# A change to a kernel

A Trainium2 kernel in raw Bass. Each change is traced through the code before it is run; then its result is given, and at the end why.

## The inputs

From the reference program:

~~~python
kernel_name = 'mk_audio_tower_d1_tok_audfeat1024_r4_a3ce44'
~~~

The reference program's inputs, by name, type and shape:

~~~text
x: float32 [64, 2, 4096]
L0_tok_W_embed: float32 [32, 2, 7]
L0_tok_b_embed: float32 [32]
L0_tok_W_proj: float32 [128, 512, 1]
L0_tok_b_proj: float32 [128]
L0_attn_W_in: float32 [256, 1024]
L0_attn_conv_w: float32 [512, 1, 4]
L0_attn_conv_b: float32 [512]
L0_attn_W_xproj: float32 [512, 33]
L0_attn_w_dt: float32 [512]
L0_attn_b_dt: float32 [512]
L0_attn_A_log: float32 [512, 16]
L0_attn_D_param: float32 [512]
L0_attn_W_out: float32 [512, 256]
L0_ffn_w_gate: float32 [256, 8]
L0_ffn_wi: float32 [8, 256, 512]
L0_ffn_wg: float32 [8, 256, 512]
L0_ffn_wo: float32 [8, 512, 256]
~~~

## The kernel

This version passes the check below. Parts that the changes do not touch are left out, as marked.

~~~python
from contextlib import ExitStack
import concourse.bass as bass
from concourse import mybir
ALU = mybir.AluOpType
ACT = mybir.ActivationFunctionType
AX_X = mybir.AxisListType.X
F32 = mybir.dt.float32
BF16 = mybir.dt.bfloat16
I32 = mybir.dt.int32
U32 = mybir.dt.uint32
P = 128
def audio_tower(nc, x, W_embed, b_embed, W_proj, b_proj, W_in, conv_w, conv_b, W_xproj, w_dt, b_dt, A_log,
                D_param, W_out, w_gate, wi, wg, wo, out):
    B, CI, L = x.shape
# ... lines 15 to 17 left out
    DS = W_proj.shape[1] // CM
    C = L // DS
# ... lines 20 to 22 left out
    NCH = DI // P
    NK = C // P
    S = A_log.shape[1]
    TAPS = conv_w.shape[2]
    R = 2 * S + 1
    E = w_gate.shape[1]
    H = wi.shape[2]
    NH = H // P
    GB = 4
    GT = GB * T
# ... lines 33 to 36 left out
    ROW = C + 2
# ... lines 38 to 40 left out
    MW = 2 * NK * H + NH * C
# ... lines 42 to 46 left out
    assert T == P and GT == 512 and C == 256 and NCH == 4 and G % 2 == 0 and S == 16 and H == 512
    rows_dram = nc.dram_tensor("expert_rows", [E * REG + P, ROW], F32).ap()
    ssm_dram = nc.dram_tensor("ssm_rows", [G, R, GT], F32).ap()
    h_dram = nc.dram_tensor("h_saved_rows", [G, P, GB * C], F32).ap()
    with ExitStack() as ctx:
        def sb(name, shape, dt=F32):
            return ctx.enter_context(nc.sbuf_tensor(name, shape, dt))
        def sem(name):
            return ctx.enter_context(nc.semaphore(name))
# ... lines 56 to 59 left out
        w_out_sb = sb("w_out_sb", [P, NCH, C])
# ... lines 61 to 68 left out
        wdt = sb("wdt", [P, NCH])
        bdt = sb("bdt", [P, NCH])
# ... lines 71 to 73 left out
        key_w = sb("key_w", [P, GB, E])
# ... lines 75 to 85 left out
        assert X_AT + 2 * SCN == E * MW
        w_moe = arena[:, :].rearrange("p (e m) -> p e m", e=E)
        delta = sb("delta", [P, NCH, GT])
        soft = sb("soft", [P, NCH, GT])
# ... lines 90 to 95 left out
        draw = sb("draw", [P, GT])
        ssm_sb = sb("ssm_sb", [R, GT])
        hnew = sb("hnew", [P, GB, C])
        hres = sb("hres", [P, GB, C])
        xw = sb("xw", [P, GB, NK, KX])
        xn = sb("xn", [P, GB, C])
        xnt = sb("xnt", [P, NK, GT])
        h2 = sb("h2", [P, GB, C])
        xt = [hres[0:KX, 2 * m:2 * m + 2, :].rearrange("p b c -> p (b c)") for m in range(2)]
        row = sb("row", [P, GB, ROW])
        xn2t = xn[:, :, :].rearrange("p (k b) c -> p k (b c)", k=NK)
        stat = sb("stat", [P, 2, GB, 6])
        mv = sb("mv", [P, 2, GB, 2])
        veps = sb("veps", [P, 2, GB])
        rstd = sb("rstd", [P, 2, GB])
        negm = sb("negm", [P, 2, GB])
        shift = sb("shift", [P, 2, GB])
        lmax = sb("lmax", [P, GB])
# ... lines 114 to 122 stand in the diff
        e_last = z[0:1, 1, 0:KX]
        bp_row = z[0:1, 2, 0:T]
        wp_sb = z[:, 3, :]
        wpt = u[:, 0, :].rearrange("p (j t) -> p j t", j=NJ)
        ne = sb("ne", [1, E])
        ebase = sb("ebase", [P, E])
        jlim = sb("jlim", [1, TOKENS // P])
        tile_no = sb("tile_no", [1, NT])
        cmp1 = z[0:1, 0, 0:E * (TOKENS // P)].rearrange("p (e j) -> p e j", e=E)
# ... lines 132 to 136 left out
        e_of, t_of, r_of, b_of = (hnew[0:1, i, 0:NT] for i in range(4))
# ... lines 138 to 142 left out
        xgt = [xnt[:, i, 0:C] for i in range(2)]
        sg = [xn2t[:, i, :] for i in range(2)]
        act = [z[:, 2 + i, :] for i in range(2)]
        actt = [z[:, i, :] for i in range(2)]
        yt = [hres[:, i, :] for i in range(2)]
        tok_id = [sb(f"tok_id{i}", [P, 1], U32) for i in range(XB)]
        tok_w = [sb(f"tok_w{i}", [P, 1]) for i in range(XB)]
        psum = ctx.enter_context(nc.psum_tensor("psum", [P, 8, 512], F32))
        dA = [psum[:, 2 * i:2 * i + 2, :] for i in range(2)]
        yacc = [psum[:, 4, :], psum[:, 7, :]]
        bank_a, bank_b = psum[:, 5, :], psum[:, 6, :]
# ... lines 154 to 160 stand in the diff
        py = [psum[:, 4, 0:C], psum[:, 5, 0:C]]
        px, pt = psum[:, 6, :], psum[:, 7, :]
        s_emb = sem("s_emb")
        s_par = sem("s_par")
        s_wts = sem("s_wts")
        s_win = sem("s_win")
        s_band0 = sem("s_band0")
        s_const = sem("s_const")
        s_ctmp = sem("s_ctmp")
        s_zero = sem("s_zero")
# ... lines 171 to 185 left out
        stat1 = sem("stat1")
        stat2 = sem("stat2")
# ... lines 188 to 207 left out
        abs_ready = sem("abs_ready")
# ... lines 209 to 217 left out
        skip_done = sem("skip_done")
        sum_done = sem("sum_done")
        gate_done = sem("gate_done")
        o_full = sem("o_full")
        h2_ready = sem("h2_ready")
        h2_stored = sem("h2_stored")
        row_ready = sem("row_ready")
        t_full = sem("t_full")
        xn2t_ready = sem("xn2t_ready")
# ... lines 227 to 232 stand in the diff
        scattered = sem("scattered")
        second_set = sem("second_set")
        first_set = sem("first_set")
        tok_step = sem("tok_step")
        dv = sem("dv")
        padded = sem("padded")
        w_loaded = sem("w_loaded")
        tab_ready = sem("tab_ready")
        pad_ready = sem("pad_ready")
# ... lines 242 to 247 left out
        silu_ready = sem("silu_ready")
        act_ready = sem("act_ready")
        at_full = sem("at_full")
        actt_ready = sem("actt_ready")
        y_full = sem("y_full")
        y_ready = sem("y_ready")
        added = sem("added")
        N_EMB = 2 + DS + SPC
        N_PAR = 6
# ... lines 257 to 263 stand in the diff
        passed = {name: sem(f"passed_{name}") for name in ("pe", "dve", "pool", "sp", "act")}
        def apart(eng, name):
            eng.sem_inc(passed[name], 1)
        def steps(eng, step, tail):
            step(0, 0, True, True, True, False)
            step(1, 1, False, True, True, False)
            with eng.Fori(2, G - 3, 2) as g:
                step(g, 0, False, False, True, False)
                step(g + 1, 1, False, False, True, False)
# ... lines 273 to 275 left out
        def load_windows(eng, g, batches):
            for b in batches:
                def win(first_row, rows_, cut, width):
                    at0 = first_row * DS - PAD + cut
                    src = x[bass.ds(g * GB + b, 1), :, at0:at0 + width]
                    return bass.AP(tensor=src.tensor, offset=src.offset,
# ... lines 282 to 291 left out
        def _(sp):
# ... lines 293 to 304 left out
            def load_x(g):
                ahead(sp, tx_full, 2 * g)
                apart(sp, "sp")
                load_windows(sp, g, range(GB))
            def save_h(g):
                sp.wait_ge(emb_free, 2 * (g + 1))
                apart(sp, "sp")
                sp.dma_start(h_dram[bass.ds(g, 1), :, :].rearrange("a p c -> (a p) c"),
                             hnew[:, :, :].rearrange("p b c -> p (b c)")).then_inc(h_saved, 16)
            def load_hres(g, saves):
                sp.wait_ge(emb_full, 2 * saves)
                apart(sp, "sp")
                sp.wait_ge(h_saved, 16 * saves)
                apart(sp, "sp")
                sp.dma_start(hres[:, :, :].rearrange("p b c -> p (b c)"),
                             h_dram[bass.ds(g, 1), :, :].rearrange("a p c -> (a p) c")).then_inc(hres_loaded, 16)
            def store_h2(g):
                sp.wait_ge(h2_ready, 2 * g + 2)
                apart(sp, "sp")
                sp.dma_start(out[bass.ds(g * GB, GB), :, :].rearrange("b o l -> o b l"), h2[:, :, :])\
                    .then_inc(h2_stored, 16)
            def spread(dst, g, first, count):
                src = ssm_dram[bass.ds(g, 1), first:first + count, :]
                return sp.dma_start(dst, bass.AP(tensor=src.tensor, offset=src.offset, ap=[[0, P], [1, count * GT]]))
            def share_ssm(g):
                sp.wait_ge(ssm_done, g + 1)
                apart(sp, "sp")
# ... lines 332 to 334 left out
                apart(sp, "sp")
                ahead(sp, relu_ready, NCH * g)
                apart(sp, "sp")
                spread(draw[:, :], g, 0, 1).then_inc(draw_loaded, 16)
                for q in range(NQ):
                    ahead(sp, dbx_ready, UN * (g - 1) + UN - NQ + q + 1)
                    apart(sp, "sp")
                    spread(flat(b_rep[:, q * QN:(q + 1) * QN, :]), g, 1 + q * QN, QN).then_inc(b_loaded[q], 16)
                    ahead(sp, hc_ready, HU * (g - 1) + HU - HC + 2 * q + 2)
                    apart(sp, "sp")
# ... lines 345 to 354 left out
            def step(g, par, first, second, more, last):
                if not first:
                    load_hres(g - 1, min(g + 2, G) if isinstance(g, int) else g + 2)
                if more:
                    load_x(g + 2)
                if not first:
# ... lines 361 to 363 left out
                if more:
# ... lines 365 to 395 left out
            def load_tile(i, k, first):
                if not first:
# ... lines 398 to 409 left out
        def _(pool):
# ... lines 411 to 418 left out
            for dst, src in ((cb, conv_b), (wdt, w_dt), (bdt, b_dt), (dpar, D_param)):
                pool.dma_start(dst[:, :], src.rearrange("(c p) -> p c", p=P), allow_slow_non_contiguous=True)\
# ... lines 421 to 425 left out
            pool.iota(key_w[:, :, :], pattern=[[0, GB], [-1, E]], base=E, channel_multiplier=0,
# ... lines 427 to 437 left out
            def rsqrt(g, which, ready, done):
                pool.wait_ge(ready, g + 1)
                apart(pool, "pool")
                pool.tensor_scalar(veps[:, which, :], mv[:, which, :, 1], EPS, 1.0, ALU.add, ALU.mult)\
                    .then_inc(pow_step[which], 1)
                pool.tensor_scalar(negm[:, which, :], mv[:, which, :, 0], -1.0, 1.0, ALU.mult, ALU.mult)\
                    .then_inc(pow_step[which], 1)
                pool.wait_ge(pow_step[which], 3 * g + 2)
                apart(pool, "pool")
                pool.tensor_tensor(rstd[:, which, :], veps[:, which, :], half[:, :], ALU.pow)\
                    .then_inc(pow_step[which], 1)
                pool.wait_ge(pow_step[which], 3 * g + 3)
                apart(pool, "pool")
                pool.tensor_tensor(shift[:, which, :], negm[:, which, :], rstd[:, which, :], ALU.mult)\
                    .then_inc(done, 1)
            def add_delta(g, c):
# ... lines 454 to 456 left out
                pool.tensor_tensor(delta[:, c, :], delta[:, c, :], soft[:, c, :], ALU.add).then_inc(delta_ready, 1)
            def make_u(g, par, c):
                pool.wait_ge(delta_ready, NCH * g + c + 1)
                ahead(pool, dbx_ready, UN * (g - 1) + NQ * (c + 1))
                pool.tensor_tensor(u[:, c, :], delta[:, c, :], xc[par][:, c, :], ALU.mult).then_inc(u_ready, 1)
            def make_dbx(g, k):
# ... lines 463 to 465 left out
                if c == 0:
                    pool.wait_ge(b_loaded[q], 16 * (g + 1))
                ahead(pool, scan_done, HU * g + 2 * k - 2)
                rep = u[:, c, :].rearrange("p (a t) -> p a t", a=1).broadcast_to([P, QN, GT])
                pool.tensor_tensor(dBx[k % 2], rep, b_rep[:, q * QN:(q + 1) * QN, :], ALU.mult).then_inc(dbx_ready, 1)
            def first_row(g):
                pool.wait_ge(slot_ready, g + 1)
                apart(pool, "pool")
                pool.wait_ge(row_ready, g + 1)
# ... lines 475 to 481 stand in the diff
                pool.tensor_scalar(tokf[:, :], tokf[:, :], float(GT), 1.0, ALU.add, ALU.mult)
# ... lines 483 to 490 stand in the diff
                    apart(pool, "pool")
                for b in (b0, b0 + 1):
                    pool.indirect_dma_start(
                        out=rows_dram[:, :], out_offset=bass.IndirectOffsetOnAxis(ap=slot[:, k, b:b + 1], axis=0),
                        in_=row[:, b, :], in_offset=None).then_inc(scattered, 16)
            def step(g, par, first, second, more, last):
                add_delta(g, 0)
                make_u(g, par, 0)
                for k in range(UN):
                    make_dbx(g, k)
                    if k in (0, 1, 4):
                        c = {0: 1, 1: 2, 4: 3}[k]
                        add_delta(g, c)
                        make_u(g, par, c)
                    if not second:
                        if k == 0:
                            second_row(g - 2)
                        if k in (1, 2):
                            scatter(g - 2, 1, 2 * (k - 1))
# ... lines 510 to 521 stand in the diff
                scatter(g - 1, 1, 2)
                rsqrt(g, 1, stat2, pow2)
                first_row(g)
                scatter(g, 0, 0)
                scatter(g, 0, 2)
                second_row(g)
                scatter(g, 1, 0)
                scatter(g, 1, 2)
            pool.wait_ge(s_const, 9)
            rsqrt(0, 0, stat1, pow1)
            steps(pool, step, tail)
            pool.wait_ge(h2_stored, 16 * G)
            def add_tile(i, k, first):
                pool.wait_ge(y_ready, i + 1)
                if not first:
                    pool.wait_ge(added, 16 * i)
                apart(pool, "pool")
                pool.indirect_dma_start(
                    out=out.rearrange("b o l -> (b o) l"),
                    out_offset=bass.IndirectOffsetOnAxis(ap=tok_id[k][:, 0:1], axis=0), in_=yt[k % 2],
                    in_offset=None, bounds_check=TOKENS - 1, oob_is_err=False, compute_op=ALU.add).then_inc(added, 16)
# ... lines 543 to 548 left out
        def _(actq):
# ... lines 550 to 554 left out
            actq.activation(w_eff[:, :], bank_b[0:KX, 0:T], ACT.Copy).then_inc(s_weffc, 1)
            def evac_xt(g, m):
                actq.wait_ge(tx_full, 2 * g + m + 1)
                if m == 0:
                    ahead(actq, h2_ready, 2 * (g - 2))
                nc.scalar.activation(xt[m], bank_a[0:KX, :], ACT.Copy).then_inc(tx_free, 1)
            def evac_h(g, m):
                actq.wait_ge(emb_full, 2 * g + m + 1)
                if m == 0:
                    ahead(actq, h_saved, 16 * g)
                dst = hnew[:, 2 * m:2 * m + 2, :].rearrange("p b c -> p (b c)")
                nc.scalar.activation(dst, bank_a, ACT.Copy).then_inc(emb_free, 1)
            def norm1(g):
                actq.wait_ge(pow1, g + 1)
                ahead(actq, xnt_full, NK * g)
                ahead(actq, l_full, g - 2)
                for b in range(GB):
                    last = nc.scalar.activation(xn[:, b, :], hnew[:, b, :], ACT.Identity, scale=rstd[:, 0, b:b + 1],
                                                bias=shift[:, 0, b:b + 1])
# ... lines 574 to 577 left out
            def evac_xi(g, c, bank=bank_a):
                actq.wait_ge(xi_full, NCH * g + c + 1)
                ahead(actq, conv_full, NCH * g + c - 1)
                nc.scalar.activation(xi[c % 2][:, :, TAPS - 1:XI], bank.rearrange("p (b t) -> p b t", b=GB), ACT.Copy)\
                    .then_inc(xi_done, 1)
            def evac_conv(g, par, c, bank=bank_a):
                actq.wait_ge(conv_full, NCH * g + c + 1)
                if c == 0:
                    ahead(actq, skip_done, NCH * (g - 1))
                    ahead(actq, u_ready, NCH * (g - 1))
                nc.scalar.activation(xc[par][:, c, :], bank, ACT.Identity, bias=cb[:, c:c + 1]).then_inc(conv_done, 1)
            def silu_x(g, par):
                actq.wait_ge(conv_done, NCH * (g + 1))
                nc.scalar.activation(xc[par], xc[par], ACT.Silu).then_inc(xc_ready, 1)
            def evac_ssm(g):
# ... lines 593 to 608 stand in the diff
                nc.scalar.activation(soft[:, :, :], soft[:, :, :], ACT.Ln, bias=1.0).then_inc(ln_ready, 1)
            def softplus_relu(g, c):
                ahead(actq, u_ready, NCH * (g - 1) + c + 1)
                ahead(actq, dA_ready, HU * (g - 1) + HC * (c + 1))
                nc.scalar.activation(delta[:, c, :], draw[:, :], ACT.Relu, scale=wdt[:, c:c + 1], bias=bdt[:, c:c + 1])\
                    .then_inc(relu_ready, 1)
            def evac_z(g, c):
                actq.wait_ge(z_full, NCH * g + c + 1)
                ahead(actq, gate_done, NCH * (g - 1) + c + 1)
# ... lines 618 to 621 left out
            def exps(g, k):
# ... lines 623 to 625 left out
                ahead(actq, hc_ready, HU * g + k - 1)
# ... lines 627 to 629 left out
                for i in range(2):
# ... lines 631 to 633 left out
                    last = nc.scalar.activation(o, d, ACT.Exp, scale=a_neg[:, c, n:n + 1])
                last.then_inc(dA_ready, 1)
            def norm2(g, part):
                if part == 0:
                    actq.wait_ge(pow2, g + 1)
                    ahead(actq, scattered, 16 * 2 * GB * g)
                for b in (2 * part, 2 * part + 1):
                    last = nc.scalar.activation(row[:, b, 0:C], h2[:, b, :], ACT.Identity, scale=rstd[:, 1, b:b + 1],
                                                bias=shift[:, 1, b:b + 1])
                if part == 1:
                    last.then_inc(row_ready, 1)
            def evac_xn2t(g, k):
                actq.wait_ge(t_full, NK * g + k + 1)
                nc.scalar.activation(xn2t[:, k, :], bank_b, ACT.Copy).then_inc(xn2t_ready, 1)
# ... lines 648 to 653 stand in the diff
                for m in range(2):
                    evac_h(0, m)
                actq.wait_ge(s_par, 16 * N_PAR)
                actq.activation(a_neg[:, :, :], a_neg[:, :, :], ACT.Exp).then_inc(s_aexp, 1)
                norm1(0)
                for k in range(NK):
                    evac_xnt(0, k)
                evac_xi(0, 0, emb_pair[0])
                for c in range(NCH):
                    if c + 1 < NCH:
                        evac_xi(0, c + 1, emb_pair[(c + 1) % 2])
                    evac_conv(0, 0, c, emb_pair[c % 2])
                silu_x(0, 0)
                evac_ssm(0)
                for m in range(2):
# ... lines 669 to 687 stand in the diff
                    if not last:
                        if k == 3:
                            norm1(g + 1)
                        if k in (5, 6):
                            evac_xnt(g + 1, k - 5)
                        if k in (7, 10, 13, 16):
                            evac_xi(g + 1, (k - 7) // 3)
                        if k in (9, 12, 15, 18):
                            evac_conv(g + 1, 1 - par, (k - 9) // 3)
                    if k == 8:
                        silu_z(g)
                    if not first:
                        if k in (12, 13):
# ... lines 701 to 708 stand in the diff
                        if k == 21:
                            evac_ssm(g + 1)
                    if more:
                        if k in (22, 23):
                            evac_xt(g + 2, k - 22)
# ... lines 714 to 735 stand in the diff
            exps(0, 0)
            steps(actq, step, tail)
            def evac_x(i, k):
                actq.wait_ge(xg_turned, i + 1)
                if not (isinstance(i, int) and i < 2):
                    actq.wait_ge(up_full, i - 1)
                nc.scalar.activation(xgt[k % 2], px[:, 0:C], ACT.Copy).then_inc(xgt_ready, 1)
            def silu(i, k):
                actq.wait_ge(gate_full, i + 1)
# ... lines 745 to 747 left out
            def weigh(i, k):
# ... lines 749 to 752 left out
                nc.scalar.activation(yt[k % 2], py[k % 2], ACT.Copy, scale=tok_w[k][:, 0:1]).then_inc(y_ready, 1)
            def tiles(i, first, last):
                for k in range(XB):
# ... lines 756 to 758 left out
                    if not (first and k == 0):
# ... lines 760 to 767 left out
        def _(dve):
            dve.memset(band, 0.0).then_inc(s_band0, 1)
            dve.memset(e_last, 0.0).then_inc(s_band0, 1)
            dve.wait_ge(s_band0, 2)
            dve.memset(e_last[:, KX - 1:KX], 1.0)
            dve.memset(xw[:, :, :, :], 0.0).then_inc(s_band0, 1)
            dve.wait_ge(s_band0, 3)
            dve.memset(xw[:, :, :, KX - 1:KX], 1.0).then_inc(s_zero, 1)
            for i in range(2):
                dve.memset(xi[i][:, :, 0:TAPS - 1], 0.0)
            dve.memset(zeros[:, :], 0.0)
            dve.memset(ones_e[:, :], 1.0).then_inc(s_zero, 1)
# ... lines 780 to 789 stand in the diff
                    ins = nc.vector.bn_aggr(mv[:, which, b, :], stat[:, which, b, :])
                ins.then_inc(ready, 1)
# ... lines 792 to 802 stand in the diff
                    dve.wait_ge(dbx_ready, UN * g + k // 2 + 1)
                h = flat(dA[k % 2])
                src = flat(dBx[(k // 2) % 2][:, 2 * (k % 2):2 * (k % 2) + 2, :])
                nc.vector.tensor_tensor_scan(h, h, src, 0.0, ALU.mult, ALU.add).then_inc(scan_done, 1)
            def times_c(g, k):
                j = k % HC
                dve.wait_ge(scan_done, HU * g + k + 1)
                if k < HC and k % 2 == 0:
                    dve.wait_ge(c_loaded[k // 2], 16 * (g + 1))
                ahead(dve, sum_done, HU * g + k - 1)
                nc.vector.tensor_tensor(flat(hc[k % 2][:, :, :]), flat(dA[k % 2]), flat(c_rep[:, 2 * j:2 * j + 2, :]),
                                        ALU.mult).then_inc(hc_ready, 1)
            def gate_y(g, c):
                dve.wait_ge(sum_done, HU * g + HC * (c + 1))
                if c == 0:
                    dve.wait_ge(z_ready, g + 1)
                    ahead(dve, o_full, 2 * g)
                nc.vector.tensor_tensor(yz[:, c, :], yacc[c % 2], z[:, c, :], ALU.mult).then_inc(gate_done, 1)
            def residual(g, m):
                dve.wait_ge(o_full, 2 * g + m + 1)
                if m == 0:
                    dve.wait_ge(hres_loaded, 16 * (g + 1))
                    ahead(dve, h2_stored, 16 * g)
                    ahead(dve, row_ready, g)
                dst = h2[:, 2 * m:2 * m + 2, :].rearrange("p b c -> p (b c)")
                src = hres[:, 2 * m:2 * m + 2, :].rearrange("p b c -> p (b c)")
                nc.vector.tensor_tensor(dst, bank_b, src, ALU.add).then_inc(h2_ready, 1)
            def after(g, k):
# ... lines 831 to 889 stand in the diff
                dve.wait_ge(s_par, 16 * N_PAR)
                for c in range(NCH):
                    for k in range(TAPS):
# ... lines 893 to 904 stand in the diff
                    if k == 1 and not first:
# ... lines 906 to 936 stand in the diff
            dve.wait_ge(slot_ready, G)
            nc.vector.tensor_copy(pad_at[:, :], counts[0:1, :]).then_inc(pad_ready, 1)
            nc.vector.tensor_tensor(ne[:, :], counts[0:1, :], ebase[0:1, :], ALU.subtract).then_inc(dv, 1)
            dve.wait_ge(dv, base + 1)
            J = TOKENS // P
            ne_b = ne[:, :].rearrange("p (e a) -> p e a", a=1).broadcast_to([1, E, J])
            jl_b = jlim[:, :].rearrange("p (a j) -> p a j", a=1).broadcast_to([1, E, J])
            nc.vector.tensor_tensor(cmp1, ne_b, jl_b, ALU.is_gt).then_inc(dv, 1)
            dve.wait_ge(dv, base + 2)
            nc.vector.tensor_reduce(nt[:, :], cmp1, AX_X, ALU.add).then_inc(dv, 1)
            dve.wait_ge(dv, base + 3)
            nc.vector.tensor_tensor_scan(tend[:, :], ones_e[:, :], nt[:, :], 0.0, ALU.mult, ALU.add).then_inc(dv, 1)
# ... lines 949 to 954 left out
            nc.vector.tensor_reduce(e_of, cmp2, AX_X, ALU.add).then_inc(dv, 1)
            nc.vector.tensor_tensor(cmp3, cmp2, nt_b, ALU.mult).then_inc(dv, 1)
            dve.wait_ge(dv, base + 7)
            nc.vector.tensor_reduce(t_of, cmp3, AX_X, ALU.add).then_inc(dv, 1)
            dve.wait_ge(dv, base + 8)
            nc.vector.tensor_tensor(r_of, tile_no[:, :], t_of, ALU.subtract).then_inc(dv, 1)
            nc.vector.tensor_scalar(b_of, e_of, float(REG), None, ALU.mult).then_inc(dv, 1)
            dve.wait_ge(dv, base + 10)
            nc.vector.scalar_tensor_tensor(out=r_of, in0=r_of, scalar=float(P), in1=b_of,
                                           op0=ALU.mult, op1=ALU.add).then_inc(dv, 1)
# ... lines 965 to 968 left out
            dve.sem_inc(tab_ready, 1)
            def meta(i, k):
# ... lines 971 to 973 left out
                nc.vector.tensor_copy(tok_id[k][:, :], xg[k][:, C:C + 1].bitcast(U32))
                nc.vector.tensor_copy(tok_w[k][:, :], xg[k][:, C + 1:C + 2]).then_inc(meta_ready, 1)
            def gated(i, k):
# ... lines 977 to 980 left out
                nc.vector.tensor_tensor(act[k % 2], pu[k % 2], sg[k % 2], ALU.mult).then_inc(act_ready, 1)
# ... lines 982 to 986 left out
            def tiles(i, first, last):
                for k in range(XB):
                    if not (first and k == 0):
# ... lines 990 to 998 left out
        def _(pe):
# ... lines 1000 to 1006 left out
            for j in range(NJ):
                nc.tensor.matmul(bank_b[0:KX, 0:T], band[:, j, :], wpt[:, j, :], start=(j == 0), stop=False)
            nc.tensor.matmul(bank_b[0:KX, 0:T], e_last, bp_row, start=False, stop=True).then_inc(s_weff, 1)
            pe.wait_ge(s_weffc, 1)
            def turn_x(g, m):
                pe.wait_ge(x_loaded, X_PER * (g + 1))
                if m == 0:
                    ahead(pe, emb_free, 2 * g)
                    ahead(pe, ssm_done, g)
                else:
                    pe.wait_ge(tx_free, 2 * g + 1)
                apart(pe, "pe")
# ... lines 1019 to 1027 left out
            def turn_xn(g, k):
                if k == 0:
                    pe.wait_ge(xn_ready, g + 1)
                    ahead(pe, z_free, NCH * g)
# ... lines 1032 to 1053 left out
            def conv(g, c, part, bank=bank_a):
                if part == 0:
                    pe.wait_ge(xi_done, NCH * g + c + 1)
                dst = bank.rearrange("p (b t) -> p b t", b=GB)
                for k in (2 * part, 2 * part + 1):
                    last = nc.tensor.matmul(dst, diag_cw[:, c, k, :], xi[c % 2][:, :, k:k + T], start=(k == 0),
                                            stop=(k == TAPS - 1))
                if part == 1:
# ... lines 1062 to 1075 left out
            def skip(g, par, c):
                ahead(pe, gate_done, NCH * g + c - 1)
# ... lines 1078 to 1084 left out
            def project_out(g, m, b):
                if m == 0 and b == 0:
                    pe.wait_ge(gate_done, NCH * (g + 1))
                    ahead(pe, slot_ready, g)
# ... lines 1089 to 1091 left out
                for c in range(NCH):
                    last = nc.tensor.matmul(bank_b[:, b * C:(b + 1) * C], yz[:, c, t0:t0 + T], w_out_sb[:, c, :],
# ... lines 1094 to 1096 left out
            def turn_row(g, k):
# ... lines 1098 to 1102 left out
                for b in range(GB):
                    last = nc.tensor.transpose(bank_b[:, b * T:(b + 1) * T], row[:, b, k * P:(k + 1) * P],
                                               ident[:, :])
                last.then_inc(t_full, 1)
            def router(g):
                pe.wait_ge(xn2t_ready, NK * (g + 1))
                for b in range(GB):
                    for k in range(NK):
                        last = nc.tensor.matmul(bank_b[:, b * E:(b + 1) * E], xn2t[:, k, b * T:(b + 1) * T],
                                                w_gate_sb[:, k, :], start=(k == 0), stop=(k == NK - 1))
                last.then_inc(l_full, 1)
            def count(g):
                pe.wait_ge(lsub_ready, g + 1)
                pe.wait_ge(mask_ready, g + 1)
                for b in range(GB + 1):
                    dst = bank_b[:, b * E:(b + 1) * E]
                    if b < GB:
                        last = nc.tensor.matmul(dst, below[:, :], mask[:, b, :], start=True, stop=(b == 0))
                    for b0 in range(b):
                        last = nc.tensor.matmul(dst, ones_bf[:, :], mask[:, b0, :], start=(b == GB and b0 == 0),
# ... lines 1123 to 1146 left out
            def step(g, par, first, second, more, last):
                for k in range(HU):
                    if k < NCH:
                        project_z(g, k, 2 * min(g + 2, G) if isinstance(g, int) else 2 * (g + 2))
                    if k in (4, 5, 6, 7) and not first:
# ... lines 1152 to 1156 left out
                            project_x(g + 1, (k - 7) // 3)
                        if k in (8, 11, 14, 17):
                            conv(g + 1, (k - 8) // 3, 0)
                        if k in (9, 12, 15, 18):
                            conv(g + 1, (k - 9) // 3, 1)
                        if k == 20:
                            x_ssm(g + 1, 1 - par)
                    if not first:
                        if k in (14, 15):
# ... lines 1166 to 1172 stand in the diff
                            turn_x(g + 2, k - 22)
                        if k in (24, 25):
                            embed(g + 2, k - 24)
                    if k % HC == 0:
                        skip(g, par, k // HC)
                    add_state(g, k)
            def tail(g):
                for m in range(2):
                    for b in range(2):
# ... lines 1182 to 1211 left out
            def down(i, k, e):
# ... lines 1213 to 1215 left out
                for q in range(NH):
                    w = w_moe[:, bass.ds(e, 1), 2 * NK * H + q * C:2 * NK * H + (q + 1) * C]\
# ... lines 1218 to 1223 left out
            def tiles(i, first, last):
                e = None
                for k in range(XB):
                    t = i + k
                    e_before = expert(t - 1) if k == 0 and not first else e if k else None
# ... lines 1229 to 1235 left out
                    if not (first and k == 0):
                        turn_act(t - 1, (k - 1) % XB)
                    hidden(t, k, e, NK * H, pu, up_full)
                    if not (first and k == 0):
# ... lines 1240 to 1267 left out
~~~

## The check

Each version is built for the chip and then run in the instruction-level simulator with its race detector on. The run must end, and the outputs must be finite and agree with the reference within bounds. A version can fail by a data race, a semaphore race, a deadlock, NaN or inf, wrong values, a read of memory that it has not written, or a refusal by the build. The simulator fills memory that was never written with NaN and refuses most reads of bytes that still belong to an earlier tile. The race detector takes semaphore waits and drains, with what follows from them, as order. Queue order serves between TensorE's matmuls and transposes, except in the row-tile case below; on another engine it does not order a compute instruction's write after an earlier compute instruction's read, whatever the distance. It also counts as data races, when nothing orders them, two engines on one PSUM bank and 32-partition quadrant, reads included; two matmuls from different row tiles of one tiling mode into one bank and quadrant; and two Pool instructions in which different Q7 cores both read or both write the same 16 partitions, the cores being counted from each operand's start partition. A wait on an engine's compute instruction covers its earlier compute instructions. Most reads of SBUF or PSUM bytes last written under another tensor's name are refused, padding included.

## Change 1, to the kernel above

~~~diff
--- before.py
+++ after.py
@@ -114,9 +114,10 @@
         ex = sb("ex", [P, GB, E])
         esum = sb("esum", [P, GB])
         einv = sb("einv", [P, GB])
-        m1 = sb("m1", [P, 2, GB])
+        second = sb("second", [P, GB])
+        esecond = sb("esecond", [P, GB])
         kmax = sb("kmax", [P, GB])
-        oh = [sb(f"oh{i}", [P, GB, E]) for i in range(2)]
+        oh = sb("oh", [P, 2, GB, E])
         mask = sb("mask", [P, GB, E], BF16)
         slot = sb("slot", [P, 2, GB], U32)
         band = z[:, 0, 0:NJ * KX].rearrange("p (j k) -> p j k", j=NJ)
@@ -154,7 +155,8 @@
         emb_pair = [bank_a, bank_b]
         def scratch(i):
             return bank_b[:, (2 + i) * GB * E:(3 + i) * GB * E].rearrange("p (b e) -> p b e", b=GB)
-        r_ex, r_gates, r_key, r_g2, r_oh, r_pos, r_eq = (scratch(i) for i in range(7))
+        r_ex, r_key, r_rest, r_eq, r_pos = (scratch(i) for i in range(5))
+        r_at = bank_b[:, 7 * GB * E:9 * GB * E].rearrange("p (k b e) -> p k b e", k=2, b=GB)
         r_slot = bank_b[:, 9 * GB * E:9 * GB * E + 2 * GB].rearrange("p (k b) -> p k b", k=2)
         pg = [psum[:, 0, :], psum[:, 1, :]]
         pu = [psum[:, 2, :], psum[:, 3, :]]
@@ -227,6 +229,7 @@
         l_full = sem("l_full")
         lsub_ready = sem("lsub_ready")
         lexp_ready = sem("lexp_ready")
+        second_exp = sem("second_exp")
         mask_ready = sem("mask_ready")
         n_full = sem("n_full")
         slot_ready = sem("slot_ready")
@@ -257,7 +260,7 @@
         N_WTS = 3
         N_DIAG = NCH * (TAPS + 1)
         X_PER = 16 * 4 * GB
-        ROUTER = 23
+        ROUTER = 16
         def ahead(eng, s, value):
             if not (isinstance(value, int) and value <= 0):
                 eng.wait_ge(s, value)
@@ -475,7 +478,7 @@
                 apart(pool, "pool")
                 pool.tensor_copy(row[:, :, C:C + 1].bitcast(I32), tokf[:, :].rearrange("p (b a) -> p b a", a=1))\
                     .then_inc(tok_step, 1)
-                pool.tensor_copy(row[:, :, C + 1:C + 2], m1[:, 0, :].rearrange("p (b a) -> p b a", a=1))\
+                pool.tensor_copy(row[:, :, C + 1:C + 2], einv[:, :].rearrange("p (b a) -> p b a", a=1))\
                     .then_inc(first_set, 1)
                 pool.wait_ge(tok_step, g + 1)
                 apart(pool, "pool")
@@ -483,8 +486,10 @@
             def second_row(g):
                 pool.wait_ge(scattered, 16 * (2 * GB * g + GB))
                 apart(pool, "pool")
-                pool.tensor_copy(row[:, :, C + 1:C + 2], m1[:, 1, :].rearrange("p (b a) -> p b a", a=1))\
-                    .then_inc(second_set, 1)
+                pool.wait_ge(second_exp, g + 1)
+                apart(pool, "pool")
+                pool.tensor_tensor(row[:, :, C + 1:C + 2], einv[:, :].rearrange("p (b a) -> p b a", a=1),
+                                   esecond[:, :].rearrange("p (b a) -> p b a", a=1), ALU.mult).then_inc(second_set, 1)
             def scatter(g, k, b0):
                 if b0 == 0:
                     pool.wait_ge((first_set, second_set)[k], g + 1)
@@ -510,12 +515,12 @@
                     if k == 0 and not last:
                         rsqrt(g + 1, 0, stat1, pow1)
                     if not first:
-                        if k == 5:
+                        if k == 6:
                             rsqrt(g - 1, 1, stat2, pow2)
-                        if k == 12:
+                        if k == 14:
                             first_row(g - 1)
-                        if k in (13, 14):
-                            scatter(g - 1, 0, 2 * (k - 13))
+                        if k in (14, 15):
+                            scatter(g - 1, 0, 2 * (k - 14))
             def tail(g):
                 second_row(g - 1)
                 scatter(g - 1, 1, 0)
@@ -593,16 +598,14 @@
                 actq.wait_ge(ssm_full, g + 1)
                 ahead(actq, ssm_stored, 16 * g)
                 nc.scalar.activation(ssm_sb[:, :], bank_a[0:R, :], ACT.Copy).then_inc(ssm_done, 1)
-            def softplus_abs(g, part):
-                if part == 0:
+            def softplus_abs(g, c):
+                if c == 0:
                     actq.wait_ge(draw_loaded, 16 * (g + 1))
                     ahead(actq, delta_ready, NCH * g)
-                for c in (2 * part, 2 * part + 1):
-                    last = nc.scalar.activation(soft[:, c, :], draw[:, :], ACT.Abs, scale=wdt[:, c:c + 1],
-                                                bias=bdt[:, c:c + 1])
-                last.then_inc(abs_ready, 1)
+                nc.scalar.activation(soft[:, c, :], draw[:, :], ACT.Abs, scale=wdt[:, c:c + 1], bias=bdt[:, c:c + 1])\
+                    .then_inc(abs_ready, 1)
             def softplus_exp(g):
-                actq.wait_ge(abs_ready, 2 * g + 2)
+                actq.wait_ge(abs_ready, NCH * (g + 1))
                 nc.scalar.activation(soft[:, :, :], soft[:, :, :], ACT.Exp, scale=-1.0).then_inc(sexp_ready, 1)
             def softplus_ln(g):
                 actq.wait_ge(sexp_ready, g + 1)
@@ -648,6 +651,10 @@
             def router_exp(g):
                 actq.wait_ge(lsub_ready, g + 1)
                 nc.scalar.activation(r_ex, ex[:, :, :], ACT.Exp).then_inc(lexp_ready, 1)
+            def second_gate(g):
+                actq.wait_ge(dv, ROUTER * g + 7)
+                ahead(actq, second_set, g)
+                nc.scalar.activation(esecond[:, :], second[:, :], ACT.Exp).then_inc(second_exp, 1)
             def front():
                 for m in range(2):
                     evac_xt(0, m)
@@ -669,19 +676,18 @@
                     evac_xt(1, m)
                 for m in range(2):
                     evac_h(1, m)
-                softplus_abs(0, 0)
-                softplus_abs(0, 1)
+                for c in range(NCH):
+                    softplus_abs(0, c)
                 softplus_exp(0)
                 softplus_ln(0)
                 for c in range(NCH):
                     softplus_relu(0, c)
             def step(g, par, first, second, more, last):
                 for k in range(HU):
-                    if k == 31 and not last:
-                        softplus_relu(g + 1, 3)
                     if k + 1 < HU:
                         exps(g, k + 1)
                     elif not last:
+                        softplus_relu(g + 1, 3)
                         exps(g + 1, 0)
                     if k < NCH:
                         evac_z(g, k)
@@ -701,8 +707,10 @@
                             norm2(g - 1, k - 12)
                         if k in (14, 15):
                             evac_xn2t(g - 1, k - 14)
-                        if k == 17:
+                        if k == 18:
                             router_exp(g - 1)
+                        if k == 21:
+                            second_gate(g - 1)
                     if not last:
                         if k == 19:
                             silu_x(g + 1, 1 - par)
@@ -714,22 +722,21 @@
                         if k in (24, 25):
                             evac_h(g + 2, k - 24)
                     if not last:
-                        if k in (24, 25):
-                            softplus_abs(g + 1, k - 24)
-                        if k == 26:
+                        if k in (23, 24, 25, 26):
+                            softplus_abs(g + 1, k - 23)
+                        if k == 27:
                             softplus_exp(g + 1)
-                        if k == 27:
+                        if k == 28:
                             softplus_ln(g + 1)
-                            softplus_relu(g + 1, 0)
-                        if k == 28:
-                            softplus_relu(g + 1, 1)
-                            softplus_relu(g + 1, 2)
+                        if k in (26, 29, 30):
+                            softplus_relu(g + 1, (26, 29, 30).index(k))
             def tail(g):
                 norm2(g, 0)
                 norm2(g, 1)
                 evac_xn2t(g, 0)
                 evac_xn2t(g, 1)
                 router_exp(g)
+                second_gate(g)
             actq.wait_ge(s_zero, 2)
             front()
             actq.wait_ge(s_diag, N_DIAG + 1)
@@ -780,10 +787,11 @@
             dve.memset(pad_row[:, :], 0.0).then_inc(s_band0, 1)
             dve.wait_ge(s_band0, 4)
             dve.memset(pad_row[:, C:C + 1].bitcast(I32), TOKENS).then_inc(s_set, 1)
-            def stats(g, which, src, ready):
+            def stats(which, src):
                 for b in range(GB):
                     ins = nc.vector.bn_stats(stat[:, which, b, :], src[:, b, :])
                 ins.then_inc(stat_step[which], 1)
+            def aggregate(g, which, ready):
                 dve.wait_ge(stat_step[which], g + 1)
                 apart(dve, "dve")
                 for b in range(GB):
@@ -792,11 +800,11 @@
             def stats1(g):
                 dve.wait_ge(emb_free, 2 * (g + 1))
                 ahead(dve, pow1, g)
-                stats(g, 0, hnew, stat1)
+                stats(0, hnew)
             def stats2(g):
                 dve.wait_ge(h2_ready, 2 * g + 2)
                 ahead(dve, pow2, g)
-                stats(g, 1, h2, stat2)
+                stats(1, h2)
             def scan(g, k):
                 dve.wait_ge(dA_ready, HU * g + k + 1)
                 if k % 2 == 0:
@@ -831,59 +839,68 @@
                 dve.wait_ge(dv, ROUTER * g + k)
             def bc(ap):
                 return ap.rearrange("p (b a) -> p b a", a=1).broadcast_to([P, GB, E])
-            def router_a(g):
+            def router_max(g):
                 dve.wait_ge(l_full, g + 1)
                 logits = bank_b[:, 0:GB * E].rearrange("p (b e) -> p b e", b=GB)
                 nc.vector.tensor_reduce(lmax[:, :], logits, AX_X, ALU.max).then_inc(dv, 1)
+            def router_sub(g):
                 after(g, 1)
+                logits = bank_b[:, 0:GB * E].rearrange("p (b e) -> p b e", b=GB)
                 nc.vector.tensor_tensor(ex[:, :, :], logits, bc(lmax[:, :]), ALU.subtract).then_inc(lsub_ready, 1)
-            def router_b(g, part):
-                if part == 0:
-                    dve.wait_ge(lexp_ready, g + 1)
-                    nc.vector.tensor_reduce(esum[:, :], r_ex, AX_X, ALU.add).then_inc(dv, 1)
-                    after(g, 2)
-                    nc.vector.reciprocal(einv[:, :], esum[:, :]).then_inc(dv, 1)
-                    after(g, 3)
-                    nc.vector.tensor_tensor(r_gates, r_ex, bc(einv[:, :]), ALU.mult).then_inc(dv, 1)
-                    ahead(dve, second_set, g)
-                if part in (1, 2):
-                    k, src, n = ((0, r_gates, 4), (1, r_g2, 10))[part - 1]
-                    after(g, n)
-                    nc.vector.tensor_reduce(m1[:, k, :], src, AX_X, ALU.max).then_inc(dv, 1)
-                    after(g, n + 1)
-                    nc.vector.tensor_tensor(r_eq, src, bc(m1[:, k, :]), ALU.is_equal).then_inc(dv, 1)
-                    after(g, n + 2)
-                    nc.vector.tensor_tensor(r_key, r_eq, key_w[:, :, :], ALU.mult).then_inc(dv, 1)
-                    after(g, n + 3)
-                    nc.vector.tensor_reduce(kmax[:, :], r_key, AX_X, ALU.max).then_inc(dv, 1)
-                    after(g, n + 4)
-                    nc.vector.tensor_tensor(oh[k][:, :, :], r_key, bc(kmax[:, :]), ALU.is_equal).then_inc(dv, 1)
-                if part == 1:
-                    after(g, 9)
-                    nc.vector.scalar_tensor_tensor(out=r_g2, in0=oh[0][:, :, :], scalar=-2.0,
-                                                   in1=r_gates, op0=ALU.mult, op1=ALU.add).then_inc(dv, 1)
-                if part == 2:
-                    nc.vector.tensor_tensor(r_oh, r_key, bc(kmax[:, :]), ALU.is_equal).then_inc(dv, 1)
-                    after(g, 16)
-                    nc.vector.tensor_tensor(mask[:, :, :], r_oh, oh[0][:, :, :], ALU.add).then_inc(mask_ready, 1)
-            def router_c(g):
+            def first_keys(g):
+                dve.wait_ge(lsub_ready, g + 1)
+                nc.vector.scalar_tensor_tensor(out=r_key, in0=ex[:, :, :], scalar=0.0, in1=key_w[:, :, :],
+                                               op0=ALU.is_ge, op1=ALU.mult).then_inc(dv, 1)
+            def largest_key(g, n):
+                after(g, n)
+                nc.vector.tensor_reduce(kmax[:, :], r_key, AX_X, ALU.max).then_inc(dv, 1)
+            def one_hot(g, n, k):
+                after(g, n)
+                nc.vector.tensor_tensor(oh[:, k, :, :], r_key, bc(kmax[:, :]), ALU.is_equal).then_inc(dv, 1)
+            def without_first(g):
+                after(g, 4)
+                nc.vector.scalar_tensor_tensor(out=r_rest, in0=oh[:, 0, :, :], scalar=-1.0e30, in1=ex[:, :, :],
+                                               op0=ALU.mult, op1=ALU.add).then_inc(dv, 1)
+            def exp_sum(g):
+                dve.wait_ge(lexp_ready, g + 1)
+                nc.vector.tensor_reduce(esum[:, :], r_ex, AX_X, ALU.add).then_inc(dv, 1)
+            def second_max(g):
+                after(g, 5)
+                ahead(dve, second_exp, g)
+                nc.vector.tensor_reduce(second[:, :], r_rest, AX_X, ALU.max).then_inc(dv, 1)
+            def exp_inverse(g):
+                after(g, 6)
+                ahead(dve, second_set, g)
+                nc.vector.reciprocal(einv[:, :], esum[:, :]).then_inc(dv, 1)
+            def second_equal(g):
+                after(g, 7)
+                nc.vector.tensor_tensor(r_eq, r_rest, bc(second[:, :]), ALU.is_equal).then_inc(dv, 1)
+            def second_keys(g):
+                after(g, 9)
+                nc.vector.tensor_tensor(r_key, r_eq, key_w[:, :, :], ALU.mult).then_inc(dv, 1)
+            def both_masks(g):
+                after(g, 12)
+                nc.vector.tensor_tensor(mask[:, :, :], oh[:, 0, :, :], oh[:, 1, :, :], ALU.add).then_inc(mask_ready, 1)
+            def positions(g):
                 dve.wait_ge(n_full, g + 1)
                 earlier = bank_b[:, 0:GB * E].rearrange("p (b e) -> p b e", b=GB)
                 cb_ = counts[:, :].rearrange("p (a e) -> p a e", a=1).broadcast_to([P, GB, E])
                 nc.vector.tensor_tensor(r_pos, earlier, cb_, ALU.add).then_inc(dv, 1)
-                after(g, 17)
+            def new_counts(g):
+                after(g, 13)
                 nc.vector.tensor_tensor(counts[:, :], bank_b[:, GB * E:(GB + 1) * E], counts[:, :], ALU.add)\
                     .then_inc(dv, 1)
-                n = 18
+            def chosen_positions(g):
+                after(g, 14)
                 for k in range(2):
-                    nc.vector.tensor_tensor(r_eq, r_pos, oh[k][:, :, :], ALU.mult).then_inc(dv, 1)
-                    after(g, n + 1)
-                    nc.vector.tensor_reduce(r_slot[:, k, :], r_eq, AX_X, ALU.add).then_inc(dv, 1)
-                    n += 2
-                    after(g, n)
+                    last = nc.vector.tensor_tensor(r_at[:, k, :, :], r_pos, oh[:, k, :, :], ALU.mult)
+                last.then_inc(dv, 1)
+            def slots(g):
+                after(g, 15)
+                nc.vector.tensor_reduce(r_slot, r_at, AX_X, ALU.add).then_inc(dv, 1)
+            def slots_out(g):
+                after(g, 16)
                 nc.vector.tensor_copy(slot[:, :, :], r_slot).then_inc(slot_ready, 1)
-                nc.vector.sem_inc(dv, 1)
-                assert n + 1 == ROUTER
             def front():
                 dve.wait_ge(s_const, 9)
                 dve.tensor_copy(counts[:, :], ebase[:, :]).then_inc(s_diag, 1)
@@ -893,12 +910,14 @@
                         dve.tensor_scalar(diag_cw[:, c, k, :], ident[:, :], cw[:, c, k:k + 1], None, ALU.mult)\
                             .then_inc(s_diag, 1)
                 stats1(0)
+                aggregate(0, 0, stat1)
                 dve.wait_ge(s_aexp, 1)
                 dve.tensor_scalar(a_neg[:, :, :], a_neg[:, :, :], -1.0, None, ALU.mult)
                 for c in range(NCH):
                     dve.tensor_scalar(diag_d[:, c, :], ident[:, :], dpar[:, c:c + 1], None, ALU.mult).then_inc(s_diag, 1)
                 dve.wait_ge(s_diag, N_DIAG + 1)
                 stats1(1)
+                aggregate(1, 0, stat1)
             def step(g, par, first, second, more, last):
                 for k in range(HU):
                     scan(g, k)
@@ -906,31 +925,81 @@
                         gate_y(g - 1, NCH - 1)
                     if k in (11, 19, 27):
                         gate_y(g, (k - 11) // HC)
+                    if not first:
+                        if k == 8:
+                            residual(g - 1, 1)
+                        if k == 10:
+                            aggregate(g - 1, 1, stat2)
+                        if k == 17:
+                            router_max(g - 1)
+                        if k == 18:
+                            first_keys(g - 1)
+                        if k == 19:
+                            one_hot(g - 1, 3, 0)
+                        if k == 20:
+                            second_max(g - 1)
+                            exp_inverse(g - 1)
+                        if k == 21:
+                            second_keys(g - 1)
+                        if k == 22:
+                            one_hot(g - 1, 11, 1)
+                        if k == 24:
+                            positions(g - 1)
+                        if k == 25:
+                            slots(g - 1)
+                    if k == 30 and more:
+                        aggregate(g + 2, 0, stat1)
                     times_c(g, k)
                     if not first:
-                        if k == 6:
+                        if k == 5:
                             residual(g - 1, 0)
                         if k == 9:
-                            residual(g - 1, 1)
                             stats2(g - 1)
                         if k == 17:
-                            router_a(g - 1)
-                        if k in (19, 20):
-                            for part in ((0, 1), (2,))[k - 19]:
-                                router_b(g - 1, part)
+                            router_sub(g - 1)
+                        if k == 18:
+                            largest_key(g - 1, 2)
+                        if k == 19:
+                            without_first(g - 1)
+                            exp_sum(g - 1)
+                        if k == 20:
+                            second_equal(g - 1)
+                        if k == 21:
+                            largest_key(g - 1, 10)
                         if k == 22:
-                            router_c(g - 1)
-                    if k == 28 and more:
+                            both_masks(g - 1)
+                        if k == 24:
+                            new_counts(g - 1)
+                            chosen_positions(g - 1)
+                        if k == 25:
+                            slots_out(g - 1)
+                    if k == 29 and more:
                         stats1(g + 2)
             def tail(g):
                 gate_y(g, NCH - 1)
                 residual(g, 0)
                 residual(g, 1)
                 stats2(g)
-                router_a(g)
-                for part in range(3):
-                    router_b(g, part)
-                router_c(g)
+                aggregate(g, 1, stat2)
+                router_max(g)
+                router_sub(g)
+                first_keys(g)
+                largest_key(g, 2)
+                one_hot(g, 3, 0)
+                without_first(g)
+                exp_sum(g)
+                second_max(g)
+                exp_inverse(g)
+                second_equal(g)
+                second_keys(g)
+                largest_key(g, 10)
+                one_hot(g, 11, 1)
+                both_masks(g)
+                positions(g)
+                new_counts(g)
+                chosen_positions(g)
+                slots(g)
+                slots_out(g)
             front()
             steps(dve, step, tail)
             base = ROUTER * G
@@ -1166,7 +1235,7 @@
                             turn_row(g - 1, k - 14)
                         if k == 16:
                             router(g - 1)
-                        if k == 21:
+                        if k == 23:
                             count(g - 1)
                     if more:
                         if k in (22, 23):
~~~

### Trace

Step 1. The diff in order.
- `m1` becomes `second` and `esecond`; `oh` becomes one tensor `[P, 2, GB, E]`.
- Scratch in `bank_b` (PSUM bank 6) becomes `r_ex, r_key, r_rest, r_eq, r_pos`, `r_at` and `r_slot`.
- New semaphore `second_exp`; `ROUTER` goes from 23 to 16.
- Pool: the gate in `first_row` is now `einv`, and in `second_row` it is `einv * esecond`; `rsqrt`, `first_row` and the scatters move to k = 6, 14 and 14/15.
- ACT: `softplus_abs` works per c; `second_gate` is added; `router_exp` moves to 18; the relu steps move.
- DVE: `stats` is split from `aggregate`; the router is split into small functions spread over k = 17 to 25, and the tail lists them.
- PE: `count` moves from 21 to 23.

Step 2. Does the `dv` count match 16? The increments in issue order are: router_max 1, first_keys 2, largest_key 3, one_hot 4, without_first 5, exp_sum 6, second_max 7, exp_inverse 8, second_equal 9, second_keys 10, largest_key 11, one_hot 12, positions 13, new_counts 14, chosen_positions 15, slots 16. `router_sub`, `both_masks` and `slots_out` increment other semaphores. The sum is 16, and each `after` covers the instruction it needs: `after(g, 5)` for `r_rest`, `after(g, 9)` for `r_eq`, `after(g, 15)` for `r_at`. `base = ROUTER * G` follows.

Step 3. Do the scratch columns overlap? The five scratches fill units 2 to 6 of GB*E, `r_at` units 7 and 8, and `r_slot` starts at 9. Logits and counts take columns 0 to (GB+1)*E, below unit 2. They are disjoint. Operands: `first_keys` has both inputs in SBUF and an fp32 output in PSUM; `second_equal` has one PSUM input, as do `without_first`'s successors. The Trainium skill allows a VectorE instruction at most one tensor input from PSUM, and no new instruction has two.

Step 4. Values. `ex` holds logits minus their maximum, so `ex >= 0.0` marks maxima. The top gate is exp(0)/sum, which is `einv`; the second is exp(second)/sum, formed in `second_row`. Removing the first with -1.0e30 leaves the runner-up. The arithmetic holds.

Step 5. Can the new placement deadlock? Take a middle step g.
- PE `router` at k = 16 needs ACT's `evac_xn2t` at k = 15, which needs `turn_row` at 14 and 15. DVE meets `router_max` at k = 17, before `times_c(g, 17)`; nothing before it needs that product.
- ACT `second_gate` at k = 21 waits for `dv` 7, from DVE k = 20, whose scan needs `exps(g, 20)`, issued on ACT at k = 19.
- PE `count` at 23 needs `both_masks` at DVE k = 22; `positions` at 24 then has `n_full`.
- Pool `rsqrt` after `make_dbx(6)` waits for `stat2` from DVE k = 10, which needs only dBx units 0 to 5.
- Pool `first_row` after `make_dbx(14)` waits for `slots_out` at DVE k = 25, which needs units 0 to 12.
No cycle shows.

Step 6. Are the new SBUF crossings guarded? `second_gate` writes `esecond` after `ahead(actq, second_set, g)`, so the Pool's earlier read is done. `second_max` rewrites `second` after `ahead(dve, second_exp, g)`. `exp_inverse` rewrites `einv` after `second_set`. In `second_row`, `einv` (dv 8) is reached through `slot_ready`, already waited on in `first_row`. These close.

Step 7. `bank_b` is shared by PE, ACT and DVE, so who touches it between `lsub_ready` and `lexp_ready`? ACT: `actq.wait_ge(lsub_ready, g + 1)` and then `activation(r_ex, ex[:, :, :], ACT.Exp)`, a write into bank 6 on all 128 partitions. DVE: `first_keys` has `dve.wait_ge(lsub_ready, g + 1)` and writes `r_key`, also bank 6, all partitions. Both wait for the same increment and neither waits for the other. The removed `router_b` began with `dve.wait_ge(lexp_ready, g + 1)` before any scratch access; that wait now stands only in `exp_sum`, after `first_keys`, `largest_key`, `one_hot` and `without_first`.

Step 8. Could the surrounding loop order them? On ACT, `router_exp(g - 1)` is at k = 18, after `exps(g, 19)`. That one carries `ahead(actq, hc_ready, HU * g + k - 1)`, which is HU*g + 18: `times_c` 0 to 17 done. `first_keys` is issued at DVE k = 18, after `scan(g, 18)`, hence after `times_c(g, 17)` and outside that wait. `evac_conv` at k = 18 waits for PE's `conv` part 1 at PE k = 18, ahead of `add_state(g, 18)`, so it does not demand DVE's k = 18 work on the printed lines.

The other direction: before `first_keys`, DVE waits for `dA_ready` of HU*g + 19, that is `exps(g, 18)`, issued on ACT at k = 17, before `router_exp`. So `router_exp` need not be done. The first DVE wait that covers it is `scan(g, 20)`, on `exps(g, 20)` from ACT k = 19, or `exp_sum`'s own wait. Everything on bank 6 from `first_keys` up to `without_first` is therefore unordered with the ACT write.

Step 9. The tail has even less between them: DVE runs `router_sub(g)`, `first_keys(g)`, `largest_key(g, 2)` and ACT runs `evac_xn2t(g, 1)`, `router_exp(g)`, meeting only at `lsub_ready`. The byte ranges `r_ex` and `r_key` are disjoint, but that does not help: the Trainium skill says accesses by two different engines to one bank and quadrant collide even at different addresses, and that the guard must be by bank and quadrant. The check counts that as a data race.

Step 10. Remaining places, briefly. `count` follows `mask_ready`, whose `after(g, 12)` covers the earlier DVE accesses. `positions` follows `n_full`. `second_gate` touches only SBUF. `softplus_relu` at k = 26 writes `delta[:, 0, :]` after `u_ready` and `dA_ready`; the full wait list of `add_delta` is left out and is not judged.

Step 11. Weighing. The count, the values and the progress of the queues hold. The fault is the bank 6 pair `first_keys` and `router_exp`, missing any order on every schedule, first in the first step with `not first` (g = 1, k = 18) and again in the tail. The forecast is that the race detector reports a PSUM bank conflict between VectorE and ScalarE.

Verdict before the run: it fails with a data race (chance of passing: 5 in 100).

### Result

The version failed with a data race.

~~~text
PsumBankConflict: PSUM bank conflict (core 0): Activation WRITE(psum) and the earlier DVE READ(psum) both use PSUM bank 6, partitions 0-31, and nothing orders them: the earlier instruction is DVE instruction #181 and engine Activation is only synchronized with DVE instructions through #174.
Prior Instruction I-4207 : DVE TensorTensor wait:S[dv]>=3 out=[dt.float32@oh_set:[[64, 128], [1, 32]]] in=[dt.float32@psum_set+3168:[[4096, 128], [1, 32]], dt.float32@kmax_set:[[4, 128], [1, 4], [0, 8]]] op=AluOpType.is_equal  update:S[dv]++1
Current Instruction I-2467 : ACT Activation wait:S[lsub_ready]>=1 out=[dt.float32@psum_set+3136:[[4096, 128], [1, 32]]] in=[dt.float32@ex_set:[[32, 128], [1, 32]], 0, 1, 0] func=ActivationFunctionType.Exp  update:S[lexp_ready]++1
Prior Instruction Traceback:
  File 
~~~

## Trying a fix

Step 7 found it: the Prior Instruction, DVE #181 waiting `dv>=3`, is `one_hot` reading `r_key` at psum+3168; the Current one is `router_exp` writing `r_ex` at psum+3136. Activation knows DVE only through #174. `first_keys` has to wait for `lexp_ready`, covering loop and tail.

~~~diff
--- before.py
+++ after.py
@@ -850,4 +850,5 @@
             def first_keys(g):
                 dve.wait_ge(lsub_ready, g + 1)
+                dve.wait_ge(lexp_ready, g + 1)
                 nc.vector.scalar_tensor_tensor(out=r_key, in0=ex[:, :, :], scalar=0.0, in1=key_w[:, :, :],
                                                op0=ALU.is_ge, op1=ALU.mult).then_inc(dv, 1)
~~~

Every VectorE scratch access of bank 6 now follows the exponential, which itself follows `router_sub`. No count changes. The new wait stands before `times_c(g, 18)`; ScalarE reaches `router_exp` after `exps(g, 19)`, which needs products only through 17, and the `conv` at PE k = 18 precedes `add_state(g, 18)`, so no cycle shows. Remaining risk: a fault elsewhere in the moved schedule, or a wait on a left-out line. Chance of passing: 85 in 100.

The patched version passed the check.

The run confirms that the one added wait closes the conflict in loop and tail, and that the moved schedule ends in the simulator; it was not run on a chip. It cures the fault. Given up is the overlap of `first_keys`, `largest_key`, `one_hot` and `without_first` with `router_exp`. The wait in `exp_sum` now asks for nothing new. Holding `r_key` and `r_rest` in SBUF would be another way to take those four off bank 6.

## Why change 1 failed

The check and the Trainium skill's PSUM page decide it: two engines on one bank and quadrant need an order, even in disjoint columns. Before the change, `router_b` took `dve.wait_ge(lexp_ready, g + 1)` ahead of any scratch access.

A chip is at risk too: that page says an overlapping pair raises `PSUM_COLLISION`, with wrong reads or dropped writes. The overlap on a chip is not run.

The trace in hindsight. Step 7 decided it. Step 8 showed that the surrounding loop adds no order, and step 11 placed the fault at g = 1. The message names `one_hot`, a later member of the window that step 7 listed, rather than `first_keys`. Steps 2, 7 and 8 hold. Of the two covering waits that step 8 names, `exp_sum`'s comes first in the queue, at k = 19. Step 10 left the `softplus_relu` waits open because `add_delta` is partly unprinted. The patched version leaves those lines alone, so its pass speaks for them in the simulator only.

To carry over. When a change moves work ahead of a cross-engine wait, check which PSUM bank each engine touches in the opened window: disjoint columns of one bank and quadrant still need an order between any two of TensorE, VectorE and ScalarE, reads included.
